# A change to a kernel

A Trainium2 kernel in Tile for eight cores. Each change is traced through the code before it is run; then its result is given, and at the end why.

## The inputs

From the reference program:

~~~python
kernel_name = 'mk_adj_preln_d2_adj_128_77babb'
~~~

The reference program's inputs, by name, type and shape, before any split over the cores:

~~~text
x: bfloat16 [8, 2048, 128]
adj: bfloat16 [2048, 2048]
L0_gnn_Theta1: bfloat16 [640, 128]
L0_gnn_bias: bfloat16 [128]
L1_gnn_w: bfloat16 [128, 128]
L1_gnn_a_src: bfloat16 [128]
L1_gnn_a_dst: bfloat16 [128]
~~~

## The kernel

This version passes the check below.

~~~python
from concourse import mybir, bass, libnrt
A = mybir.AluOpType
AF = mybir.ActivationFunctionType
BF = mybir.dt.bfloat16
F32 = mybir.dt.float32
NB = 16
EPS = 1e-5
POOL_TT = {(1, 1), (1, 2), (2, 2), (0, 3), (2, 3)}
def input_shard_spec():
    return {"x": (("core_a", "core_b", "hbm"), None, None)}
def route(arm, dst_rank):
    lg = arm.logical - arm.logical % 8 + dst_rank
    lg %= libnrt.TRN2_NUM_CORES_PER_NODE
    pd = libnrt.logical_to_physical_core_id(lg, arm.node_id_4, trn_type="TRN2")
    ps = arm.pa.phys
    pa = libnrt.PhysicalAddress.from_phys(pd)
    assert pd // 8 == ps // 8
    return pa, libnrt.get_dma_mask_from_physical(ps, pd)
def arrivals(arm, dst_rank):
    n = 0
    base = arm.logical - arm.logical % 8
    pd = libnrt.logical_to_physical_core_id((base + dst_rank) % 128, arm.node_id_4, trn_type="TRN2")
    for r in range(8):
        ps = libnrt.logical_to_physical_core_id((base + r) % 128, arm.node_id_4, trn_type="TRN2")
        n += libnrt.get_dma_mask_from_physical(ps, pd).bit_count()
    return n
def kernel(tc, ins, outs):
    nc = tc.nc
    x, adj = ins["x"], ins["adj"]
    out = outs[0]
    pid = nc.partition_id()
    def rows(ap):
        return ap.rearrange("(c p t) f -> p c t f", c=4, t=4)
    evd = nc.dram_tensor("evd", [4, 8, 128, 512], BF)
    groups = [list(range(8))]
    with tc.sbuf_pool(name="sb", bufs=1) as sb, tc.sbuf_pool(name="wk", bufs=3) as wk, \
            tc.psum_pool(name="pp", bufs=2) as pp:
        xs = sb.tile([128, NB, 128], BF, name="xs")
        a = [sb.tile([128, 2048], BF, name=f"a{k}") for k in range(NB)]
        th = sb.tile([128, 5, 128], BF, name="th")
        wext = sb.tile([128, 129], BF, name="wext")
        bias = sb.tile([1, 128], BF, name="bias")
        asd = sb.tile([128, 2, 128], BF, name="asd")
        for c in range(4):
            nc.sync.dma_start(out=xs[:, 4 * c:4 * c + 4, :], in_=rows(x[0])[:, c])
        av = rows(adj)
        for k in range(NB):
            nc.sync.dma_start(out=a[k][:], in_=av[:, k // 4, k % 4])
            if k == 2:
                nc.sync.dma_start(out=th[:], in_=ins["L0_gnn_Theta1"].rearrange("(m f) o -> f m o", m=5))
                nc.sync.dma_start(out=wext[:, 0:128], in_=ins["L1_gnn_w"][:, :])
                nc.sync.dma_start(out=bias[:], in_=ins["L0_gnn_bias"].rearrange("(a f) -> a f", a=1))
                nc.sync.dma_start(out=asd[:, 0, :], in_=ins["L1_gnn_a_src"].rearrange("(a f) -> a f", a=1).to_broadcast([128, 128]))
                nc.sync.dma_start(out=asd[:, 1, :], in_=ins["L1_gnn_a_dst"].rearrange("(a f) -> a f", a=1).to_broadcast([128, 128]))
        own = sb.tile([128, 2048], BF, name="own")
        nc.sync.dma_start(out=own[:], in_=adj.rearrange("(s t) w -> s t w", t=4)[bass.ds((pid // 4 + 2) * 128, 128), bass.ds(pid % 4, 1), :]
                          .rearrange("s a w -> s (a w)"))
        idn = sb.tile([128, 128], BF, name="idn")
        nc.gpsimd.memset(idn[:], 0.0)
        nc.gpsimd.affine_select(out=idn[:], in_=idn[:], pattern=[[-1, 128]], compare_op=A.not_equal,
                                fill=1.0, base=0, channel_multiplier=1)
        ones = sb.tile([1, 128], BF, name="ones")
        nc.gpsimd.memset(ones[:], 1.0)
        zer = sb.tile([1, 258], BF, name="zer")
        nc.gpsimd.memset(zer[:], 0.0)
        epst = sb.tile([128, 1], F32, name="epst")
        nc.gpsimd.memset(epst[:], EPS)
        def layernorm(src, dst):
            st = wk.tile([128, 4, 6], F32, name="st")
            mv = wk.tile([128, 4, 2], F32, name="mv")
            for t in range(4):
                nc.vector.bn_stats(st[:, t, :], src[:, t, :])
                nc.vector.bn_aggr(mv[:, t, :], st[:, t, :])
            rs = wk.tile([128, 4], F32, name="rs")
            nc.scalar.activation(rs[:], mv[:, :, 1], AF.Ln, bias=epst[:])
            nc.scalar.activation(rs[:], rs[:], AF.Exp, scale=-0.5)
            nm = wk.tile([128, 4], F32, name="nm")
            nc.vector.scalar_tensor_tensor(nm[:], mv[:, :, 0], -1.0, rs[:], A.mult, A.mult)
            for t in range(4):
                nc.scalar.activation(dst[:, t, :], src[:, t, :], AF.Relu, bias=nm[:, t:t + 1], scale=rs[:, t:t + 1])
        nc.scalar.preload_act_table_set("natural_log_exp_and_others")
        h0 = [sb.tile([128, 4, 128], BF, name=f"h0_{c}") for c in range(4)]
        h0T = [sb.tile([128, 8, 128], BF, name=f"h0T_{c}") for c in range(2)]
        for c in range(4):
            layernorm(xs[:, 4 * c:4 * c + 4, :], h0[c][:])
        t24 = wk.tile([128, 128], F32, name="t24")
        nc.vector.tensor_tensor(t24[:], th[:, 2, :], th[:, 4, :], A.add)
        thA = sb.tile([128, 128], BF, name="thA")
        nc.vector.tensor_tensor(thA[:], th[:, 0, :], t24[:], A.subtract)
        thB = sb.tile([128, 128], BF, name="thB")
        nc.vector.tensor_tensor(thB[:], th[:, 1, :], th[:, 3, :], A.add)
        thC = sb.tile([128, 128], BF, name="thC")
        nc.vector.tensor_scalar(thC[:], t24[:], 2.0, None, A.mult)
        wa = sb.tile([128, 2], F32, name="wa")
        for q in range(2):
            tmp = wk.tile([128, 128], F32, name="wtmp")
            nc.vector.tensor_tensor(tmp[:], wext[:, 0:128], asd[:, q, :], A.mult)
            nc.vector.reduce_sum(wa[:, q:q + 1], tmp[:], axis=mybir.AxisListType.X)
        nc.vector.tensor_copy(wext[:, 128:129], wa[:, 1:2])
        wsb = sb.tile([128, 128], BF, name="wsb")
        nc.vector.memset(wsb[:], 1.0)
        nc.vector.tensor_scalar(wsb[:], wsb[:], wa[:, 0:1], None, A.mult)
        mA = [[sb.tile([128, 4, 512], BF, name=f"mA{jc}{ic}") for ic in range(2)] for jc in range(4)]
        mB = [sb.tile([128, 8, 512], BF, name=f"mB{jc}") for jc in range(4)]
        wv = [a[k][:].rearrange("p (c q t) -> p c t q", c=4, t=4) for k in range(NB)]
        wo = own[:].rearrange("p (c q t) -> p c t q", c=4, t=4)
        p1T = [sb.tile([128, 512], BF, name=f"p1T{c}") for c in range(4)]
        p1v = [p1T[c][:].rearrange("p (q t) -> p t q", t=4) for c in range(4)]
        with tc.psum_pool(name="p1", bufs=1) as p1:
            acc = [p1.tile([128, 512], F32, name=f"acc{q}") for q in range(4)]
            for k in range(NB):
                for q in range(4):
                    nc.tensor.matmul(acc[q][:], lhsT=h0[k // 4][:, k % 4, :], rhs=a[k][:, 512 * q:512 * q + 512],
                                     start=(k == 0), stop=(k == NB - 1))
                if k < 8 and k % 2 == 1:
                    for jc in range(4):
                        pt = pp.tile([128, 4, 256], BF, name="pt")
                        for t in range(4):
                            for kk in range(2):
                                nc.tensor.transpose(pt[:, t, 128 * kk:128 * kk + 128], wv[k - 1 + kk][:, jc, t, :], idn[:])
                        i0 = 128 * ((k - 1) % 4)
                        nc.vector.tensor_scalar(mA[jc][k // 4][:, :, i0:i0 + 256], pt[:], 0.0, None, A.is_gt)
                if k in (9, 11):
                    h = (k - 9) // 2
                    pt = pp.tile([128, 8, 128], BF, name="pt")
                    for j in range(8):
                        nc.tensor.transpose(pt[:, j, :], h0[2 * h + j // 4][:, j % 4, :], idn[:])
                    nc.scalar.copy(h0T[h][:], pt[:])
            for q in range(4):
                (nc.vector.tensor_copy if q % 2 == 0 else nc.scalar.copy)(p1T[q][:], acc[q][:])
        cc_cm = tc.collective(replica_groups=groups, shared_outs=[m[:] for m in mB] + [evd[:, :, :, :]], sems=8)
        cc = cc_cm.__enter__()
        mo = [sb.tile([128, 512], BF, name=f"mo{jc}") for jc in range(4)]
        for h in range(2):
            pt = pp.tile([128, 8, 128], BF, name="pt")
            for j in range(8):
                nc.tensor.transpose(pt[:, j, :], wo[:, 2 * h + j // 4, j % 4, :], idn[:])
            for g in range(2):
                nc.vector.tensor_scalar(mo[2 * h + g][:].rearrange("p (a b) -> p a b", a=4), pt[:, 4 * g:4 * g + 4, :], 0.0, None, A.is_gt)
        Z = [sb.tile([128, 4, 128], BF, name=f"Z{c}") for c in range(4)]
        for c in range(4):
            pz = pp.tile([128, 4, 128], F32, name="pz")
            for t in range(4):
                nc.tensor.matmul(pz[:, t, :], lhsT=h0T[c // 2][:, 4 * (c % 2) + t, :], rhs=thB[:], start=True, stop=False)
                nc.tensor.matmul(pz[:, t, :], lhsT=p1v[c][:, t, :], rhs=thC[:], start=False, stop=True)
            (nc.vector.tensor_copy if c % 2 == 0 else nc.scalar.copy)(Z[c][:], pz[:])
        for jc in range(4):
            inc = cc.remote_dma_broadcast_einops(mB[jc][:], mo[jc][:], remote_sem=cc.sems[jc], repeat="R p f -> S p R f")
            cc.wait_inc(cc.sems[jc], inc, acquire=[mB[jc][:]])
        x1 = [sb.tile([128, 4, 128], F32, name=f"x1_{c}") for c in range(4)]
        hh = [sb.tile([128, 4, 129], BF, name=f"hh{c}") for c in range(4)]
        dq = [sb.tile([128, 4], F32, name=f"dq{c}") for c in range(4)]
        dv = [sb.tile([128, 4], F32, name=f"dv{c}") for c in range(4)]
        r = sb.tile([128, 4, 512], BF, name="r")
        h2T = [sb.tile([128, 4, 128], BF, name=f"h2T{c}") for c in range(4)]
        def hop2(c):
            pz = pp.tile([128, 4, 128], F32, name="pz")
            for t in range(4):
                for k in range(NB):
                    nc.tensor.matmul(pz[:, t, :], lhsT=wv[k][:, c, t, :], rhs=Z[k // 4][:, k % 4, :], start=(k == 0), stop=False)
                nc.tensor.matmul(pz[:, t, :], lhsT=h0T[c // 2][:, 4 * (c % 2) + t, :], rhs=thA[:], start=False, stop=False)
                nc.tensor.matmul(pz[:, t, :], lhsT=ones[:], rhs=bias[:], start=False, stop=True)
            return pz
        def post(c, pz):
            nc.vector.scalar_tensor_tensor(x1[c][:], pz[:], 0.0, xs[:, 4 * c:4 * c + 4, :], A.max, A.add)
            h2 = wk.tile([128, 4, 128], BF, name="h2")
            layernorm(x1[c], h2)
            pt = pp.tile([128, 8, 128], BF, name="pt")
            for t in range(4):
                nc.tensor.transpose(pt[:, t, :], h2[:, t, :], idn[:])
            nc.scalar.copy(h2T[c][:], pt[:, 0:4, :])
            ps = pp.tile([128, 512], F32, name="ps", tag="pt")
            nc.tensor.matmul(ps[:], lhsT=wsb[:], rhs=h2T[c][:].rearrange("p a b -> p (a b)"), start=True, stop=True)
            nc.scalar.activation(r[:, c, :], ps[:], AF.Exp, scale=0.8)
            for hf in range(2):
                ph = pp.tile([128, 2, 129], F32, name="ps", tag="pt")
                for t in range(2):
                    nc.tensor.matmul(ph[:, t, :], lhsT=h2T[c][:, 2 * hf + t, :], rhs=wext[:], start=True, stop=True)
                b0 = 2 * hf
                nc.scalar.activation(dq[c][:, b0:b0 + 2], ph[:, :, 128], AF.Exp, scale=0.8)
                nc.scalar.activation(dv[c][:, b0:b0 + 2], ph[:, :, 128], AF.Exp, scale=0.2)
                for t in range(2):
                    nc.scalar.activation(hh[c][:, b0 + t, 0:128], ph[:, t, 0:128], AF.Copy, scale=dv[c][:, b0 + t:b0 + t + 1])
                nc.vector.tensor_copy(hh[c][:, b0:b0 + 2, 128], dv[c][:, b0:b0 + 2])
        def T(jc, ic):
            if ic < 2:
                m = mA[jc][ic][:]
                tt = wk.tile([128, 4, 512], BF, name="tt", bufs=4)
                for t in range(4):
                    nc.vector.tensor_scalar(tt[:, t, :], r[:, ic, :], dq[jc][:, t:t + 1], 1.0, A.mult, A.max)
            else:
                m = mB[jc][:, 4 * (ic - 2):4 * (ic - 2) + 4, :]
                tt = wk.tile([128, 4, 512], BF, name="tt", bufs=4)
                tv = tt[:].rearrange("p i (j b) -> p i j b", j=4)
                for t in range(4):
                    nc.vector.tensor_scalar(tv[:, :, t, :], r[:, ic, :].rearrange("p (i b) -> p i b", i=4),
                                            dq[jc][:, t:t + 1], 1.0, A.mult, A.max)
            (nc.gpsimd if (jc, ic) in POOL_TT else nc.vector).tensor_tensor(m, m, tt[:], A.mult)
        def P(jc, jb, ic, ib):
            if ic < 2:
                return mA[jc][ic][:, jb, 128 * ib:128 * ib + 128]
            return mB[jc][:, 4 * (ic - 2) + ib, 128 * jb:128 * jb + 128]
        pg = {}
        def gat(ic, jcs, p2):
            if ic not in pg:
                pg[ic] = [p2.tile([128, 2, 129], F32, name=f"pg{ic}_{h}", tag=f"pg{ic % 2}_{h}") for h in range(2)]
                for h in range(2):
                    nc.tensor.matmul(pg[ic][h][:].rearrange("p a b -> p (a b)"), lhsT=zer[:, 0:128], rhs=zer[:],
                                     start=True, stop=False, skip_group_check=True)
            for jc in jcs:
                for jb in range(4):
                    for t in range(4):
                        nc.tensor.matmul(pg[ic][t // 2][:, t % 2, :], lhsT=P(jc, jb, ic, t), rhs=hh[jc][:, jb, :],
                                         start=False, stop=(jc == 3 and jb == 3), skip_group_check=True)
        res = {}
        def fin(ic):
            res[ic] = wk.tile([128, 4, 128], BF, name="res", bufs=4)
            for h in range(2):
                rc = wk.tile([128, 2], F32, name="rc")
                nc.vector.reciprocal(rc[:], pg[ic][h][:, :, 128])
                for t in range(2):
                    nc.vector.scalar_tensor_tensor(res[ic][:, 2 * h + t, :], pg[ic][h][:, t, 0:128], rc[:, t:t + 1],
                                                   x1[ic][:, 2 * h + t, :], A.mult, A.add)
        ov = out[:, :, :].rearrange("r (c p t) f -> c r p (t f)", c=4, t=4)
        def send(ics):
            for arm in tc.SwitchCoreId([mybir.EngineType.Pool], n=256):
                pa, mask = route(arm, 0)
                for ic in ics:
                    cc.remote_dma(evd[ic, arm.logical % 8], res[ic][:].rearrange("p a b -> p (a b)"),
                                  remote_sem=cc.sems[4 + ic], pid=pa.pnc, routing_id=pa.rid, dma_engine_mask=mask)
                if arm.logical % 8 == 0:
                    for ic in ics:
                        cc.wait_inc(cc.sems[4 + ic], arrivals(arm, 0), acquire=[evd[ic]])
            for ic in ics:
                nc.sync.dma_start(out=ov[ic], in_=evd[ic], cond=pid == 0)
        with tc.psum_pool(name="p2", bufs=1) as p2:
            z0 = hop2(0)
            z1 = hop2(1)
            post(0, z0)
            z2 = hop2(2)
            post(1, z1)
            T(0, 0)
            z3 = hop2(3)
            post(2, z2)
            for jc, ic in [(1, 0), (1, 1), (0, 1)]:
                T(jc, ic)
            post(3, z3)
            for jc, ic in [(2, 0), (2, 1), (1, 2), (0, 2), (2, 2)]:
                T(jc, ic)
            gat(0, [0, 1, 2], p2)
            for jc, ic in [(3, 0), (3, 1), (3, 2)]:
                T(jc, ic)
            gat(1, [0, 1, 2], p2)
            gat(0, [3], p2)
            fin(0)
            for jc, ic in [(0, 3), (1, 3), (2, 3), (3, 3)]:
                T(jc, ic)
            gat(1, [3], p2)
            fin(1)
            gat(2, [0, 1, 2, 3], p2)
            fin(2)
            gat(3, [0, 1, 2, 3], p2)
            fin(3)
            send([0, 1])
            send([2, 3])
        cc_cm.__exit__(None, None, None)
~~~

## The check

Each version is built for the chip and then run in the instruction-level simulator with its race detector on. The run must end, and the outputs must be finite and agree with the reference within bounds. A version can fail by a data race, a semaphore race, a deadlock, NaN or inf, wrong values, a read of memory that it has not written, or a refusal by the build. The simulator fills memory that was never written with NaN and refuses most reads of bytes that still belong to an earlier tile. Tile gives a tile its slot at its first write; tiles of one tag take their slots in the order in which the code first writes them, while other ready work may be reordered; a deadlock over slots is found when the kernel is built.

## Change 1, to the kernel above

~~~diff
--- before.py
+++ after.py
@@ -5,7 +5,6 @@
 F32 = mybir.dt.float32
 NB = 16
 EPS = 1e-5
-POOL_TT = {(1, 1), (1, 2), (2, 2), (0, 3), (2, 3)}
 def input_shard_spec():
     return {"x": (("core_a", "core_b", "hbm"), None, None)}
 def route(arm, dst_rank):
@@ -39,17 +38,23 @@
         a = [sb.tile([128, 2048], BF, name=f"a{k}") for k in range(NB)]
         th = sb.tile([128, 5, 128], BF, name="th")
         wext = sb.tile([128, 129], BF, name="wext")
-        bias = sb.tile([1, 128], BF, name="bias")
+        bias = sb.tile([128, 128], BF, name="bias")
+        nc.vector.memset(bias[:], 0.0)
+        zer = sb.tile([128, 512], BF, name="zer")
+        nc.vector.memset(zer[:], 0.0)
+        one0 = sb.tile([128, 128], BF, name="one0")
+        nc.vector.memset(one0[:], 0.0)
+        nc.vector.memset(one0[0:1, :], 1.0)
         asd = sb.tile([128, 2, 128], BF, name="asd")
         for c in range(4):
             nc.sync.dma_start(out=xs[:, 4 * c:4 * c + 4, :], in_=rows(x[0])[:, c])
         av = rows(adj)
         for k in range(NB):
             nc.sync.dma_start(out=a[k][:], in_=av[:, k // 4, k % 4])
-            if k == 2:
+            if k == 11:
                 nc.sync.dma_start(out=th[:], in_=ins["L0_gnn_Theta1"].rearrange("(m f) o -> f m o", m=5))
                 nc.sync.dma_start(out=wext[:, 0:128], in_=ins["L1_gnn_w"][:, :])
-                nc.sync.dma_start(out=bias[:], in_=ins["L0_gnn_bias"].rearrange("(a f) -> a f", a=1))
+                nc.sync.dma_start(out=bias[0:1, :], in_=ins["L0_gnn_bias"].rearrange("(a f) -> a f", a=1))
                 nc.sync.dma_start(out=asd[:, 0, :], in_=ins["L1_gnn_a_src"].rearrange("(a f) -> a f", a=1).to_broadcast([128, 128]))
                 nc.sync.dma_start(out=asd[:, 1, :], in_=ins["L1_gnn_a_dst"].rearrange("(a f) -> a f", a=1).to_broadcast([128, 128]))
         own = sb.tile([128, 2048], BF, name="own")
@@ -59,13 +64,9 @@
         nc.gpsimd.memset(idn[:], 0.0)
         nc.gpsimd.affine_select(out=idn[:], in_=idn[:], pattern=[[-1, 128]], compare_op=A.not_equal,
                                 fill=1.0, base=0, channel_multiplier=1)
-        ones = sb.tile([1, 128], BF, name="ones")
-        nc.gpsimd.memset(ones[:], 1.0)
-        zer = sb.tile([1, 258], BF, name="zer")
-        nc.gpsimd.memset(zer[:], 0.0)
         epst = sb.tile([128, 1], F32, name="epst")
         nc.gpsimd.memset(epst[:], EPS)
-        def layernorm(src, dst):
+        def layernorm(src, dst, nd):
             st = wk.tile([128, 4, 6], F32, name="st")
             mv = wk.tile([128, 4, 2], F32, name="mv")
             for t in range(4):
@@ -74,15 +75,22 @@
             rs = wk.tile([128, 4], F32, name="rs")
             nc.scalar.activation(rs[:], mv[:, :, 1], AF.Ln, bias=epst[:])
             nc.scalar.activation(rs[:], rs[:], AF.Exp, scale=-0.5)
-            nm = wk.tile([128, 4], F32, name="nm")
-            nc.vector.scalar_tensor_tensor(nm[:], mv[:, :, 0], -1.0, rs[:], A.mult, A.mult)
-            for t in range(4):
+            if nd < 4:
+                nm = wk.tile([128, 4], F32, name="nm")
+                nc.vector.scalar_tensor_tensor(nm[:], mv[:, :, 0], -1.0, rs[:], A.mult, A.mult)
+            if nd:
+                tmp = wk.tile([128, 4, 128], BF, name="lnt")
+                for t in range(nd):
+                    nc.vector.tensor_scalar(tmp[:, t, :], src[:, t, :], mv[:, t, 0:1], rs[:, t:t + 1], A.subtract, A.mult)
+                nc.vector.tensor_scalar(dst[:, 0:nd, :], tmp[:, 0:nd, :], 0.0, None, A.max)
+            for t in range(nd, 4):
                 nc.scalar.activation(dst[:, t, :], src[:, t, :], AF.Relu, bias=nm[:, t:t + 1], scale=rs[:, t:t + 1])
         nc.scalar.preload_act_table_set("natural_log_exp_and_others")
         h0 = [sb.tile([128, 4, 128], BF, name=f"h0_{c}") for c in range(4)]
         h0T = [sb.tile([128, 8, 128], BF, name=f"h0T_{c}") for c in range(2)]
-        for c in range(4):
-            layernorm(xs[:, 4 * c:4 * c + 4, :], h0[c][:])
+        with tc.manual_schedule(engines={mybir.EngineType.Activation}):
+            for c in range(4):
+                layernorm(xs[:, 4 * c:4 * c + 4, :], h0[c][:], 4 if c == 0 else 2)
         t24 = wk.tile([128, 128], F32, name="t24")
         nc.vector.tensor_tensor(t24[:], th[:, 2, :], th[:, 4, :], A.add)
         thA = sb.tile([128, 128], BF, name="thA")
@@ -108,6 +116,8 @@
         p1v = [p1T[c][:].rearrange("p (q t) -> p t q", t=4) for c in range(4)]
         with tc.psum_pool(name="p1", bufs=1) as p1:
             acc = [p1.tile([128, 512], F32, name=f"acc{q}") for q in range(4)]
+            for w in range(10):
+                nc.tensor.matmul(acc[w % 4][:], lhsT=zer[:, 0:128], rhs=zer[:], start=True, stop=True)
             for k in range(NB):
                 for q in range(4):
                     nc.tensor.matmul(acc[q][:], lhsT=h0[k // 4][:, k % 4, :], rhs=a[k][:, 512 * q:512 * q + 512],
@@ -159,16 +169,16 @@
                 for k in range(NB):
                     nc.tensor.matmul(pz[:, t, :], lhsT=wv[k][:, c, t, :], rhs=Z[k // 4][:, k % 4, :], start=(k == 0), stop=False)
                 nc.tensor.matmul(pz[:, t, :], lhsT=h0T[c // 2][:, 4 * (c % 2) + t, :], rhs=thA[:], start=False, stop=False)
-                nc.tensor.matmul(pz[:, t, :], lhsT=ones[:], rhs=bias[:], start=False, stop=True)
+                nc.tensor.matmul(pz[:, t, :], lhsT=one0[:], rhs=bias[:], start=False, stop=True)
             return pz
         def post(c, pz):
             nc.vector.scalar_tensor_tensor(x1[c][:], pz[:], 0.0, xs[:, 4 * c:4 * c + 4, :], A.max, A.add)
             h2 = wk.tile([128, 4, 128], BF, name="h2")
-            layernorm(x1[c], h2)
+            layernorm(x1[c], h2, 2)
             pt = pp.tile([128, 8, 128], BF, name="pt")
             for t in range(4):
                 nc.tensor.transpose(pt[:, t, :], h2[:, t, :], idn[:])
-            nc.scalar.copy(h2T[c][:], pt[:, 0:4, :])
+            nc.vector.tensor_copy(h2T[c][:], pt[:, 0:4, :])
             ps = pp.tile([128, 512], F32, name="ps", tag="pt")
             nc.tensor.matmul(ps[:], lhsT=wsb[:], rhs=h2T[c][:].rearrange("p a b -> p (a b)"), start=True, stop=True)
             nc.scalar.activation(r[:, c, :], ps[:], AF.Exp, scale=0.8)
@@ -182,20 +192,19 @@
                 for t in range(2):
                     nc.scalar.activation(hh[c][:, b0 + t, 0:128], ph[:, t, 0:128], AF.Copy, scale=dv[c][:, b0 + t:b0 + t + 1])
                 nc.vector.tensor_copy(hh[c][:, b0:b0 + 2, 128], dv[c][:, b0:b0 + 2])
-        def T(jc, ic):
-            if ic < 2:
-                m = mA[jc][ic][:]
-                tt = wk.tile([128, 4, 512], BF, name="tt", bufs=4)
-                for t in range(4):
-                    nc.vector.tensor_scalar(tt[:, t, :], r[:, ic, :], dq[jc][:, t:t + 1], 1.0, A.mult, A.max)
-            else:
-                m = mB[jc][:, 4 * (ic - 2):4 * (ic - 2) + 4, :]
-                tt = wk.tile([128, 4, 512], BF, name="tt", bufs=4)
-                tv = tt[:].rearrange("p i (j b) -> p i j b", j=4)
-                for t in range(4):
-                    nc.vector.tensor_scalar(tv[:, :, t, :], r[:, ic, :].rearrange("p (i b) -> p i b", i=4),
-                                            dq[jc][:, t:t + 1], 1.0, A.mult, A.max)
-            (nc.gpsimd if (jc, ic) in POOL_TT else nc.vector).tensor_tensor(m, m, tt[:], A.mult)
+        def T(jc, ics, pool=()):
+            tt = wk.tile([128, 4, 512 * len(ics)], BF, name="tt", tag=f"tt{len(ics)}")
+            rr = r[:, ics[0]:ics[-1] + 1, :].rearrange("p a b -> p (a b)")
+            for t in range(4):
+                nc.vector.tensor_scalar(tt[:, t, :], rr, dq[jc][:, t:t + 1], 1.0, A.mult, A.max)
+            for n, ic in enumerate(ics):
+                w = tt[:, :, 512 * n:512 * n + 512]
+                if ic < 2:
+                    m = mA[jc][ic][:]
+                else:
+                    m = mB[jc][:, 4 * (ic - 2):4 * (ic - 2) + 4, :].rearrange("p i (j b) -> p i j b", j=4)
+                    w = w.rearrange("p j (i b) -> p i j b", i=4)
+                (nc.gpsimd if ic in pool else nc.vector).tensor_tensor(m, m, w, A.mult)
         def P(jc, jb, ic, ib):
             if ic < 2:
                 return mA[jc][ic][:, jb, 128 * ib:128 * ib + 128]
@@ -203,9 +212,10 @@
         pg = {}
         def gat(ic, jcs, p2):
             if ic not in pg:
-                pg[ic] = [p2.tile([128, 2, 129], F32, name=f"pg{ic}_{h}", tag=f"pg{ic % 2}_{h}") for h in range(2)]
+                pool, tag = [(p2, "pg0"), (p2, "pg1"), (pp, "pz"), (pp, "pt")][ic]
+                pg[ic] = [pool.tile([128, 2, 129], F32, name=f"pg{ic}_{h}", tag=tag) for h in range(2)]
                 for h in range(2):
-                    nc.tensor.matmul(pg[ic][h][:].rearrange("p a b -> p (a b)"), lhsT=zer[:, 0:128], rhs=zer[:],
+                    nc.tensor.matmul(pg[ic][h][:].rearrange("p a b -> p (a b)"), lhsT=zer[:, 0:128], rhs=zer[:, 0:258],
                                      start=True, stop=False, skip_group_check=True)
             for jc in jcs:
                 for jb in range(4):
@@ -233,34 +243,34 @@
                         cc.wait_inc(cc.sems[4 + ic], arrivals(arm, 0), acquire=[evd[ic]])
             for ic in ics:
                 nc.sync.dma_start(out=ov[ic], in_=evd[ic], cond=pid == 0)
-        with tc.psum_pool(name="p2", bufs=1) as p2:
-            z0 = hop2(0)
-            z1 = hop2(1)
-            post(0, z0)
-            z2 = hop2(2)
-            post(1, z1)
-            T(0, 0)
-            z3 = hop2(3)
-            post(2, z2)
-            for jc, ic in [(1, 0), (1, 1), (0, 1)]:
-                T(jc, ic)
-            post(3, z3)
-            for jc, ic in [(2, 0), (2, 1), (1, 2), (0, 2), (2, 2)]:
-                T(jc, ic)
-            gat(0, [0, 1, 2], p2)
-            for jc, ic in [(3, 0), (3, 1), (3, 2)]:
-                T(jc, ic)
-            gat(1, [0, 1, 2], p2)
+        with tc.psum_pool(name="p2", bufs=2) as p2:
+            post(0, hop2(0))
+            post(1, hop2(1))
+            post(2, hop2(2))
+            post(3, hop2(3))
+            T(0, [0])
+            T(1, [0, 1], pool=[1])
+            T(0, [1])
+            T(2, [0, 1], pool=[1])
+            T(1, [2], pool=[2])
+            T(0, [2])
+            T(2, [2])
+            for ic in range(3):
+                gat(ic, [0, 1, 2], p2)
+            T(3, [0, 1], pool=[1])
             gat(0, [3], p2)
             fin(0)
-            for jc, ic in [(0, 3), (1, 3), (2, 3), (3, 3)]:
-                T(jc, ic)
+            send([0])
+            T(3, [2, 3])
+            gat(2, [3], p2)
+            fin(2)
             gat(1, [3], p2)
             fin(1)
-            gat(2, [0, 1, 2, 3], p2)
-            fin(2)
+            send([1])
+            send([2])
+            for jc in range(3):
+                T(jc, [3])
             gat(3, [0, 1, 2, 3], p2)
             fin(3)
-            send([0, 1])
-            send([2, 3])
+            send([3])
         cc_cm.__exit__(None, None, None)
~~~

### Trace

**Step 1. The hunks, in order.**
- `POOL_TT` goes; its one reader, the old `T`, goes too.
- `bias` becomes `[128, 128]` and `zer` `[128, 512]`. `one0` `[128, 128]` replaces `ones`, and VectorE memsets are added.
- The weight DMAs move from `k == 2` to `k == 11`, and the bias lands in `bias[0:1, :]`.
- `layernorm` gains `nd` and a VectorE path with a new `wk` tile `lnt`.
- The four initial calls sit in `tc.manual_schedule` for Activation.
- Ten warm-up matmuls write `acc`.
- The bias matmul in `hop2` contracts 128 rows, and the `h2T` copy moves to VectorE.
- `T` takes a list of `ics`, with tags `tt1` and `tt2` at the pool's default `bufs`.
- `gat` places `pg` in `p2` tags `pg0`, `pg1` and in `pp` tags `pz`, `pt`. `p2` has `bufs=2`.
- The final sequence is reordered, with one `send` per `ic`.

**Step 2. Constants and bias.** Does the wider contraction keep the bias sum? `one0` is zero except row 0, which is 1. `bias` is zero except row 0, which receives the DMA after its memset. Each output element is 1 * bias[f] + 127 zeros. The overlapping memset and DMA are both tile accesses that Tile orders. `one0[0:1, :]` starts at partition 0. The values hold.

**Step 3. `layernorm`.** For `nd=4`, `nm` is not created; `range(4, 4)` is empty, so it is not read. For `nd=2`, `nm` is written in full and columns 2 and 3 are read. The VectorE branch writes `tmp[:, 0:nd, :]` and reads exactly that slice: max((x - mean) * rs, 0) matches Relu(rs*x - mean*rs) apart from bf16 rounding. `mv[:, t, 0:1]` and `rs[:, t:t + 1]` are both F32, so they share one dtype, as two pointer scalars of one VectorE instruction must. In `post`, `src` is F32 `x1[c]` and `dst` is the tile `h2`; both index alike.

**Step 4. Manual Activation order.** Can the pinned order cycle? For each `c` it is Ln, Exp, then Relu at t=2,3 (none for c=0). Each waits on VectorE statistics of the same `c`, which wait on DMA into `xs`. Nothing of an earlier `c` waits on a later one. Three slots of `st`, `mv`, `rs`, `lnt` rotate: c=3 takes slot 0 after c=0's readers, which precede it. No cycle shows.

**Step 5. Warm-up and PSUM.** `acc[w % 4]` gets zeros with `start=True, stop=True`. The k=0 matmul also has `start=True`, so it overwrites. The operands are `[128,128]` and `[128,512]`, one bank of output. Banks: `pp` has tags `pt` and `pz`, 2 each, which is 4. `p1` had 4 and is closed. `p2` has two tags times 2, which is 4. The total is 8, exactly the PSUM size.

**Step 6. `pg` slots.** ic=0 takes both `pg0` slots and ic=1 both `pg1` slots. ic=2 takes the two `pz` slots after `hop2(2)` and `hop2(3)`, whose reader is the `x1` instruction in `post`. ic=3 takes the two `pt` slots after the last `ph` tiles of `post(3)`. No later tile uses `pz` or `pt`. The opening matmul has `rhs=zer[:, 0:258]` and 258 output columns, clears the bank's bits and sets those of its own columns; later ones add with `start=False`. This closes.

**Step 7. `T` by index.** `T(1, [0, 1])`: `rr` has 1024 columns and `tt` is `[128, 4, 1024]`; `w` for n=1 is columns 512:1024, shape `[4, 512]`, like `mA[1][1]`. `T(3, [2, 3])`: n=1 gives columns 512 to 1023 as `p i j b`, and `m` is `mB[3][:, 4:8]` as `p i j b`, matching `P`'s column `128*jb`. Every pair (jc, ic) is made once before its `gat`: for ic=1, jc=1,0,2 and then 3; for ic=3, jc=3 and then 0,1,2. GpSimd sees only SBUF operands.

**Step 8. SBUF space.** The new tags `tt1`, `tt2`, `lnt` grow `wk`, so can `sb` and `wk`, both open to the end, still fit? Bytes per partition:
- `sb`, first part: xs 4096, a 65536, th 1280, wext 258, bias 256, zer 1024, one0 256, asd 512, own 4096, idn 256, epst 4. Sum 77574.
- h0 4096, h0T 4096, thA/B/C 768, wa 8, wsb 256: running 86798.
- mA 8 * 4096 = 32768, mB 4 * 8192 = 32768: running 152334.
- p1T 4096, mo 4096, Z 4096, x1 8192, hh 4128, dq and dv 128, r 4096, h2T 4096: running 185262.
- `wk`: st 288, mv 96, rs 48, nm 48, t24 1536, wtmp 1536, lnt 3072, h2 3072, res 4096, rc 24: 13816.
- `tt1`: 4 * 512 * 2 = 4096, times 3 = 12288. `tt2`: 8192 times 3 = 24576.

The total is 185262 + 13816 + 36864 = 235942 bytes, about 230.4 KiB. The Trainium skill's SBUF page gives trn2 224 KiB active per partition (229376), about 208 KiB (212992) after the descriptor scratch. The sum exceeds both.

**Step 9. The same sum for the passing code.** The old `tt` was 4096 * 4 = 16384, there was no `lnt`, and `zer` was 516. That gives 235942 - 20480 - 3072 - 508 = 211882, under 212992 by about 1 KiB. So the count agrees with a kernel that fitted narrowly, and the change adds 24060 bytes. If `lnt` shared a tag with `wtmp` through the variable name `tmp`, only 1536 bytes would come back, which is not enough. No tile of `sb` shares a tag with another, so none of that space is reused.

**Step 10. Sends.** `send([0])` and the others each use `cc.sems[4 + ic]` once, with the wait count from `arrivals` unchanged. `res` has `bufs=4` for four tiles. Nothing new is unordered here.

**Step 11. Weighing.** Logic, banks and slots close. The SBUF total is over the physical partition on any schedule and would be met while building. The forecast is a refusal for lack of space; the remaining doubt is whether the allocator reuses space between distinct tags by lifetime.

Verdict before the run: the build refuses it (chance of passing: 10 in 100).

### Result

The version was refused by the build.

~~~text
ValueError: Not enough space for pool "wk" with 49.65625 kb per partition, max_allocated=0 in MemoryType.SB. There was 26.625 kb per partition left
Pool allocated at kernel.py:49
~~~

## Trying a fix

Steps 8 and 9 found this fault. The 49.65625 kb of "wk" are Step 8's 13816 + 36864 bytes plus 168 of padding in `rs`, `nm` and `rc`; 26.625 kb were left. One slot each for `tt1` and `tt2` frees the missing 23584 bytes and keeps the paired `T`.

~~~diff
--- before.py
+++ after.py
@@ -194,5 +194,5 @@
                 nc.vector.tensor_copy(hh[c][:, b0:b0 + 2, 128], dv[c][:, b0:b0 + 2])
         def T(jc, ics, pool=()):
-            tt = wk.tile([128, 4, 512 * len(ics)], BF, name="tt", tag=f"tt{len(ics)}")
+            tt = wk.tile([128, 4, 512 * len(ics)], BF, name="tt", tag=f"tt{len(ics)}", bufs=1)
             rr = r[:, ics[0]:ics[-1] + 1, :].rearrange("p a b -> p (a b)")
             for t in range(4):
~~~

Two slots of `tt1` and two of `tt2` go, 8192 + 16384 bytes, so "wk" asks for 26272 bytes of the 27264 left. Each `tt` is written and read within its own `T`, so the next first write of its tag waits only for finished multiplies, and no slot cycle forms. The narrow margin holds by exact count. The doubt is a fault that the early refusal hid, in the manual Activation order or the four-dimensional multiply. Chance of passing: 83 in 100.

The patched version passed the check.

The run confirms that one slot per tag makes `wk` fit and that the check then finds no second fault; the patched version was not run on a chip. The patch cures the fault for the check and keeps the paired `T`. It gives up overlap: the next `tt` of a tag waits for the last multiply reading the previous one. `own`, unread after its transposes, could hold `r` and free 4096 bytes for another `tt1` slot.

## Why change 1 failed

The refusing message states this comparison. Before the change one tag `tt` with `bufs=4` took 16384 bytes and there was no `lnt`, so `wk` was 27296 against 27744 left: a margin of 448 bytes.

On a chip. The build refuses this version, so no program exists and nothing reaches a chip.

The trace in hindsight. Step 8 decided it, with the right cause. Its figures omit the rounding to 32 bytes. False, by the message: `wk` as 13816 + 36864 is 50680, but the true need is 50848; `rs`, `nm` and `rc` take 96 each, not 48, 48 and 24. "235942" becomes 236416 on the same rounding, with `sb` at 185568. Step 9's "211882" becomes 212384, its "about 1 KiB" margin 448 bytes by the message, and "adds 24060" 24032. Step 11's doubt is settled for `wk`: the total counts every tag in full, with no reuse by lifetime. The patched version needs 26272 bytes there, 992 under what is left.

To carry over. When a change splits one tile tag of an SBUF pool into several by size, adds a tag to such a pool, enlarges a tag's largest tile or raises its `bufs`, sum each tag's largest tile (rounded up to 32 bytes per partition) times `bufs` and compare it with what the other pools leave.
